# A change to a kernel

A Trainium2 kernel in Tile. Each change is traced through the code before it is run; then its result is given, and at the end why.

## The inputs

From the reference program:

~~~python
kernel_name = 'mk_metaformer_d2_conv_nchw128_0a6681'
~~~

The reference program's inputs, by name, type and shape:

~~~text
x: float32 [2, 128, 64, 64]
L0_conv_b1_offw: float32 [2, 128, 1, 1]
L0_conv_b1_offb: float32 [2]
L0_conv_b1_modw: float32 [1, 128, 1, 1]
L0_conv_b1_modb: float32 [1]
L0_conv_b1_regw: float32 [256, 128, 1, 1]
L0_conv_b1_gng: float32 [256]
L0_conv_b1_gnb: float32 [256]
L0_conv_b2_offw: float32 [2, 128, 1, 1]
L0_conv_b2_offb: float32 [2]
L0_conv_b2_modw: float32 [1, 128, 1, 1]
L0_conv_b2_modb: float32 [1]
L0_conv_b2_regw: float32 [256, 128, 1, 1]
L0_conv_b2_gng: float32 [256]
L0_conv_b2_gnb: float32 [256]
L0_conv_b3_offw: float32 [18, 128, 3, 3]
L0_conv_b3_offb: float32 [18]
L0_conv_b3_modw: float32 [9, 128, 3, 3]
L0_conv_b3_modb: float32 [9]
L0_conv_b3_regw: float32 [256, 128, 3, 3]
L0_conv_b3_gng: float32 [256]
L0_conv_b3_gnb: float32 [256]
L0_conv_b4_offw: float32 [98, 128, 7, 7]
L0_conv_b4_offb: float32 [98]
L0_conv_b4_modw: float32 [49, 128, 7, 7]
L0_conv_b4_modb: float32 [49]
L0_conv_b4_regw: float32 [256, 128, 7, 7]
L0_conv_b4_gng: float32 [256]
L0_conv_b4_gnb: float32 [256]
L0_conv_pool_w: float32 [256, 128, 1, 1]
L0_conv_pool_gng: float32 [256]
L0_conv_pool_gnb: float32 [256]
L0_conv_fuse_w: float32 [128, 1280, 1, 1]
L0_conv_fuse_gng: float32 [128]
L0_conv_fuse_gnb: float32 [128]
L0_ffn_router_w: float32 [128, 8]
L0_ffn_router_b: float32 [8]
L0_ffn_expert_w: float32 [8, 128, 128]
L0_ffn_expert_b: float32 [8, 128]
L1_conv_in_proj_w: float32 [512, 128]
L1_conv_dwconv_w: float32 [512, 1, 5, 5]
L1_conv_conv1d_w: float32 [256, 1, 4]
L1_conv_conv1d_b: float32 [256]
L1_conv_x_proj_w: float32 [40, 256]
L1_conv_dt_proj_w: float32 [256, 8]
L1_conv_dt_proj_b: float32 [256]
L1_conv_A_log: float32 [256, 16]
L1_conv_D: float32 [256]
L1_conv_out_proj_w: float32 [128, 256]
L1_conv_ca_fc1_w: float32 [16, 256]
L1_conv_ca_fc2_w: float32 [256, 16]
L1_conv_sa_conv_w: float32 [1, 2, 7]
L1_ffn_gate_w: float32 [64, 128]
L1_ffn_gate_b: float32 [64]
L1_ffn_weight1: float32 [64, 129, 512]
L1_ffn_weight2: float32 [64, 513, 128]
~~~

## The kernel

This version passes the check below. Parts that the changes do not touch are left out, as marked.

~~~python
import functools
from collections import deque
from contextlib import ExitStack
from itertools import chain
import concourse.bass as bass
import concourse.tile as tile
from concourse import mybir
from concourse._compat import with_exitstack
F32 = mybir.dt.float32
I32 = mybir.dt.int32
AF = mybir.ActivationFunctionType
ALU = mybir.AluOpType
AX = mybir.AxisListType
PSUM = bass.MemoryType.PSUM
ET = mybir.EngineType
DRAM = bass.MemoryType.DRAM
P = 128
B = 2
C = 128
H = W = 64
N = H * W
NT = N // P
GT = 4
OT = 2
# ... lines 25 to 27 left out
NG = NT // GT
BRANCH = [(1, 0), (1, 0), (3, 1), (7, 3)]
TAPS = [(j, ky, kx, p) for j, (k, p) in enumerate(BRANCH) for ky in range(k) for kx in range(k)]
NTAP = len(TAPS)
FIRST = [0, 1, 2, 11]
NO = 3 * NTAP
TW = H + 3
E0 = 8
E1 = 64
HID = 512
DS = 16
# ... lines 39 to 46 left out
XR, XC = 14, 35
# ... lines 48 to 55 left out
class Env:
    def __init__(self, tc, ctx, d):
        self.tc, self.nc, self.d = tc, tc.nc, d
        cp = ctx.enter_context(tc.tile_pool(name="const", bufs=1))
# ... lines 60 to 74 left out
def token_norm_gen(env, pool, tag, src, dst, eps):
# ... lines 76 to 79 left out
    for j in range(GT):
        nc.vector.bn_stats(st[:, j, :], src[:, j, :])
        nc.vector.bn_aggr(mv[:, j, :], st[:, j, :])
    yield from rstd_gen(nc, rs, mv[:, :, 1], eps)
    for j in range(GT):
        nc.vector.tensor_scalar(
            dst[:, j, :], src[:, j, :], mv[:, j, 0:1], rs[:, j : j + 1], ALU.subtract, ALU.mult
# ... lines 87 to 89 left out
    for _ in token_norm_gen(*args):
        pass
def transpose4(nc, ident, ps, srcs):
    for j, s in enumerate(srcs):
        nc.tensor.transpose(ps[:, j, :], s, ident)
def group_coefs_gen(env, pool, pp, mv, gamma, beta, gm, k, eps, tag):
# ... lines 96 to 98 left out
    ps = pp.tile([P, 2, k], F32, name=tag + "_ps", tag="m")
    nc.vector.tensor_copy(m, mv[:, :, 0])
    nc.tensor.matmul(ps[:, 0, :], gm, m, start=True, stop=True)
    for _ in range(4):
        yield
    nc.vector.tensor_copy(mg, ps[:, 0, :])
# ... lines 105 to 107 left out
    nc.tensor.matmul(ps[:, 1, :], gm, d, start=True, stop=True)
    for _ in range(4):
        yield
    nc.vector.tensor_copy(v, ps[:, 1, :])
# ... lines 112 to 117 left out
class Side:
# ... lines 119 to 122 left out
    def step(self):
        while self.todo:
            try:
                return next(self.todo[0]) or SMALL
            except StopIteration:
                self.todo.popleft()
        return 0.0
    def drain(self):
        while self.todo:
            self.step()
def mixed(gens, n):
    todo, live = deque(gens), deque()
    while todo or live:
        if todo and len(live) < n:
            live.append(todo.popleft())
        gen = live.popleft()
        try:
            weight = next(gen)
            live.append(gen)
            yield weight
        except StopIteration:
            pass
def together(gens, n):
    for _ in mixed(gens, n):
        pass
class L0Conv:
    def __init__(self, env, ctx, x1):
        tc, nc, d = env.tc, env.nc, env.d
        self.env, self.x1 = env, x1
        pool = lambda name, bufs, **kw: ctx.enter_context(tc.tile_pool(name=name, bufs=bufs, **kw))
        wp = pool("l0w", 1)
        self.dp = pool("l0d", 1, space=DRAM)
        self.gn = wp.tile([P, 2, 10], F32, name="gn")
        self.gnf = wp.tile([P, 2], F32, name="gnf")
        self.stats = [wp.tile([P, 8, NG, 6], F32, name=f"stats{b}") for b in range(B)]
        self.xm = [wp.tile([P, 1], F32, name=f"xm{b}") for b in range(B)]
        self.table = [self.dp.tile([TW * TW, 4 * C], F32, name=f"table{b}", tag=f"table{b}") for b in range(B)]
        self.yd = [self.dp.tile([8, P, N], F32, name=f"yd{b}", tag=f"yd{b}") for b in range(B)]
        self.xp = [self.dp.tile([P, H + 6, W + 6], F32, name=f"xp{b}", tag=f"xp{b}") for b in range(B)]
        self.fd = [self.dp.tile([P, N], F32, name=f"fd{b}", tag=f"fd{b}") for b in range(B)]
        dram = lambda name, shape, dt: self.dp.tile(shape, dt, name=name, tag=name)
        self.w4d = {(1, g): dram(f"w4d{g}", [P, GT, NTAP, 4], F32) for g in range(NG)}
        self.idxd = {(1, g): dram(f"idxd{g}", [P, GT, NTAP], I32) for g in range(NG)}
        self.normed = set()
    def open_offsets(self, pool):
# ... lines 168 to 177 left out
        self.xsum = wp.tile([P, NG], F32, name="xsum")
        self.sp = pool("l0n", 1)
        self.op = pool("l0o", 1)
    def load_weights(self):
# ... lines 182 to 190 left out
        for r, at in ((0, 0), (2, 26)):
            src = d["wout"][:, at : at + 14, :].rearrange("p (y x) o -> p y x o", y=2)
            for c, x, n in ((0, 0, 2), (5, 2, 3), (2, 5, 2)):
                for y in range(2):
                    load(wa[:, r + y, c : c + n, :], src[:, y, x : x + n, :])
        load(self.obias, d["obias"].partition_broadcast(P))
        base, row = d["c_base"], OT * 2 * NTAP
        for il in range(4):
            own = self.base[il * 32 : (il + 1) * 32]
            at = base.offset + (il % 2) * 2 * NTAP
            load(own[:, 0:2, :], bass.AP(base.tensor, at, [[0, 32], [W * row, 2], [1, NTAP]]))
            at = base.offset + NTAP
            load(own[:, 2:4, :], bass.AP(base.tensor, at, [[2 * row, 32], [row, 2], [1, NTAP]]))
# ... lines 204 to 226 left out
        self.env.nc.sync.dma_start(out=self.regw[c], in_=self.env.d["regw"][:, c * CH : (c + 1) * CH, :])
    def zero_table(self, b):
# ... lines 229 to 231 left out
        for y in (0, TW - 2):
            to = flat[y * P * n : (y + 2) * P * n].rearrange("(t p n) -> p t n", t=2, p=P)
            nc.sync.dma_start(out=to, in_=z[:, :n].unsqueeze(1).to_broadcast([P, 2, n]))
        yield
        to = bass.AP(flat.tensor, flat.offset + (2 * TW - 2) * 4 * C, [[TW * 4 * C, H], [4 * C, 4], [1, 4 * C]])
        nc.sync.dma_start(out=to, in_=z[:H, :].unsqueeze(1).to_broadcast([H, 4, 4 * C]))
        yield
        for y in (0, 3 + H):
# ... lines 240 to 242 left out
    def norm(self, b, pp, tag):
        yield from self.zero_table(b)
        yield from mixed([self.norm_group(b, g, self.sp, pp, tag, slack=2) for g in range(NG)], 2)
        yield from self.norm_end(b)
    def norm_group(self, b, g, sp, pp, tag, xc=None, xn=None, slack=0):
        env, nc = self.env, self.env.nc
# ... lines 249 to 259 left out
        nc.scalar.copy(xn, pt)
        for _ in range(2 + slack):
# ... lines 262 to 265 left out
        at = self.padc[g % 2][:, :, 3 : 3 + W]
        nc.scalar.copy(at, pb.rearrange("p j (y x) -> p (j y) x", x=W))
        for dy in range(2):
            for dx in range(2):
                q = 2 * dy + dx
                to = tab[2 - dy : 2 - dy + H, 2 - dx : 2 - dx + W, q * C : (q + 1) * C]
                to = to.rearrange("(t two) x c -> two x t c", two=2)
                for yl in range(2):
                    nc.sync.dma_start(
                        out=to[yl][:, g * GT : (g + 1) * GT, :], in_=xn[yl * W : (yl + 1) * W, :, :]
                    )
        nc.scalar.dma_start(out=xp[:, 3 + 8 * g : 11 + 8 * g, :], in_=self.padc[g % 2])
        for _ in range(2 + slack):
            yield
        nc.vector.tensor_reduce(self.xsum[:, g : g + 1], at, AX.XY, ALU.add)
        yield
    def norm_end(self, b):
        nc = self.env.nc
        xm = self.xm[b]
        nc.vector.tensor_reduce(xm, self.xsum, AX.X, ALU.add)
# ... lines 286 to 288 left out
    def offset_stream(self, runs, ahead=None):
# ... lines 290 to 292 left out
        def piece():
            nonlocal arith
            if todo:
# ... lines 296 to 298 left out
                else:
                    todo.popleft()
# ... lines 301 to 307 left out
        for b, g, dst in runs:
            while not (ahead or b in self.normed):
# ... lines 310 to 326 left out
            for fill in FILLS:
                self.p_f.rotate(-1)
                po = self.p_f[0].tile([P, 2, NO], F32, name="po")
                for i, name in enumerate(fill):
# ... lines 331 to 343 left out
        while todo:
            yield from piece()
        for _ in arith:
# ... lines 347 to 350 left out
        self.env.nc.sync.dma_start(out=stage, in_=self.xp[b][:, y0 : y0 + XR, :])
        return stage
    def across(self, stage):
        nc = self.env.nc
        even, odd = stage[:, :, 0::2], stage[:, :, 1::2]
        nc.scalar.copy(self.xd[:, 1], odd)
# ... lines 357 to 366 left out
    def windows(self, name):
# ... lines 368 to 372 left out
        if a == "o":
            src = view(self.xd, k * XR * XC + XC, [(1, n), (2 * XC, r), (1, 32)])
        else:
            src = view(self.yd0 if a == "d" else self.yd1, k * r * XC, [(1, n), (XC, r), (1, 32)])
        self.env.nc.scalar.copy(t, src)
        return t
    def products(self, po, name, wins):
# ... lines 380 to 390 left out
        taps = [(m, n, u, v) for m, u in enumerate(STREAMS[a]) for n, v in enumerate(STREAMS[b])]
# ... lines 392 to 394 left out
        for i, (m, n, u, v) in enumerate(taps):
            r = rank(u, v)
            at = 33 if r == 0 else 6 if r == 1 and i else 0
            todo.append(
                functools.partial(
                    nc.tensor.matmul,
                    po[:, at:],
                    win(m, n),
                    weights(u, v)[:, 6:] if at == 6 else weights(u, v),
# ... lines 404 to 408 left out
    def combine(self, fill, po, run, g, idx, w4, store):
        nc = self.env.nc
        two = lambda ap: ap.unsqueeze(1).to_broadcast([P, 2, NO])
# ... lines 412 to 416 left out
        def new(other):
            run["raw"] = self.op.tile([P, OT, NO], F32, name="raw")
            add(run["raw"], run["to"], two(other))
        def first():
            run["to"] = self.op.tile([P, OT, NO], F32, name="to")
            add(run["to"], two(one(0)), two(self.obias))
            add(run["to"][:, 0, :], run["to"][:, 0, :], one(1))
        def second():
            add(run["to"][:, 1, :], run["to"][:, 1, :], one(0))
# ... lines 426 to 436 left out
    def corners(self, y0, py, raw, idx, w4, store):
        nc, sp = self.env.nc, self.op
        yxm = sp.tile([P, 3, OT, NTAP], F32, name="yxm")
        for i, (k, _) in enumerate(BRANCH):
            o, n = 3 * FIRST[i], k * k
            for s in range(3):
                src = raw[:, :, o + s * n : o + (s + 1) * n]
                dst = yxm[:, s, :, FIRST[i] : FIRST[i] + n]
                if s == 0:
                    bs = self.base[:, py : py + 1, FIRST[i] : FIRST[i] + n].to_broadcast([P, OT, n])
                    nc.vector.scalar_tensor_tensor(dst, bs, float(y0), src, ALU.add, ALU.add)
                elif s == 1:
                    nc.vector.tensor_tensor(dst, self.base[:, 2:4, FIRST[i] : FIRST[i] + n], src, ALU.add)
                else:
                    nc.scalar.activation(dst, src, AF.Sigmoid)
            if i % 2:
                yield
        pos = yxm[:, 0:2, :, :].rearrange("p s j t -> p (s j t)")
        nc.vector.tensor_scalar(pos, pos, -2.0, H + 0.5, ALU.max, ALU.min)
# ... lines 456 to 460 left out
        nc.vector.tensor_copy(ii, pos)
        nc.vector.tensor_copy(fl, ii)
        yield
        nc.vector.tensor_tensor(up, fl, pos, ALU.is_gt)
        nc.vector.tensor_tensor(fl, fl, up, ALU.subtract)
        yield
        nc.vector.tensor_tensor(fr, pos, fl, ALU.subtract)
# ... lines 468 to 500 left out
    def run(self, build, after):
        env, tc, nc = self.env, self.env.tc, self.env.nc
        pools = lambda ctx: lambda name, bufs, **kw: ctx.enter_context(tc.tile_pool(name=name, bufs=bufs, **kw))
        with ExitStack() as ctx:
# ... lines 505 to 509 left out
            self.pending, self.held = [], deque()
# ... lines 511 to 518 left out
            with (
                tc.tile_pool(name="nrm", bufs=3) as sp,
                tc.tile_pool(name="nrmp", bufs=4, space=PSUM) as pp,
            ):
                xs = []
                for g in range(NG):
# ... lines 525 to 532 left out
                own = lambda g: xn[:, g % GT, :].rearrange("p (j c) -> p j c", c=C)
                norms = [self.norm_group(0, g, sp, pp, "nrm", x, own(g)) for g, x in enumerate(xs)]
# ... lines 535 to 538 left out
                others.add(mixed(norms[2:], 3))
# ... lines 540 to 542 left out
                while others.todo:
# ... lines 544 to 554 left out
            self.pending = [(n, functools.partial(self.load_chunk, c)) for n, c in ((1, 1), (3, 2))]
# ... lines 556 to 563 left out
            rest.add(self.norm(1, p_m, "misc"), more(), build)
            ahead = {}
            def runs():
                for g in range(1, NG):
# ... lines 568 to 570 left out
                yield 1, NG - 1, None
            conv.add(self.offset_stream(runs()))
            for g in range(NG):
# ... lines 574 to 579 left out
            side = ctx.enter_context(tc.tile_pool(name="l0ps", bufs=2, space=PSUM))
            rest.add(after(0, side))
            cur = self.load_group(1, 0)
            for g in range(NG):
                nxt = self.load_group(1, g + 1) if g + 1 < NG else None
# ... lines 585 to 592 left out
    def gather(self, b, v, idx, t, tiles):
        for j in tiles:
            self.env.nc.gpsimd.indirect_dma_start(
# ... lines 596 to 598 left out
                in_offset=bass.IndirectOffsetOnAxis(ap=idx[:, j, t : t + 1], axis=0),
            )
    def sample(self, b, g, idx, w4, conv, rest, pace, after):
        env, nc = self.env, self.env.nc
# ... lines 603 to 616 left out
        if not self.held:
            self.held.append(fetch(idx, 0))
        for br, (k, _) in enumerate(BRANCH):
            for t in range(FIRST[br], FIRST[br] + k * k):
# ... lines 621 to 624 left out
                if t + 1 < NTAP:
                    self.held.append(fetch(idx, t + 1))
                elif after():
                    self.held.append(fetch(after()[0], 0))
                v = self.held.popleft()
                v4 = v.rearrange("p j (q c) -> p j q c", q=4)
                w = pw[:, :, tw, :].unsqueeze(3).to_broadcast([P, GT, 4, C])
# ... lines 632 to 638 left out
                nc.scalar.copy(st, pt.rearrange("p j t -> p (j t)"))
                self.late.append(functools.partial(self.product, b, g, br, t, st))
                if len(self.late) > 2:
                    self.late.popleft()()
# ... lines 643 to 649 left out
    def product(self, b, g, br, t, st):
        nc = self.env.nc
        self.made[b] += 1
        first, last = t == FIRST[br], t == FIRST[br] + BRANCH[br][0] ** 2 - 1
        if first:
            self.out = [self.p_o.tile([P, 512], F32, name="out") for _ in range(2)]
        for half in range(2):
            nc.tensor.matmul(
# ... lines 658 to 661 left out
                stop=last,
            )
        c = t // CH
        if t % CH == CH - 1 and not (b == B - 1 and g == NG - 1 and c + 3 >= NCH):
            self.pending.append((4, functools.partial(self.load_chunk, (c + 3) % NCH)))
        if last:
            for half in range(2):
                r = 2 * br + half
                ys = self.stp.tile([P, 512], F32, name="ys", bufs=4)
                nc.scalar.copy(ys, self.out[half])
                nc.scalar.dma_start(out=self.yd[b][r, :, g * 512 : (g + 1) * 512], in_=ys)
                self.pending.append((4, functools.partial(nc.vector.bn_stats, self.stats[b][:, r, g, :], ys)))
    def finish(self, b, fp, sp, pp, cs):
        env, nc, d = self.env, self.env.nc, self.env.d
        x1, stats, xm = self.x1[b], self.stats[b], self.xm[b]
        ps = lambda shape, name: pp.tile(shape, F32, name=name, tag="m")
# ... lines 678 to 682 left out
        while self.made[b] < NG * NTAP or self.pending:
# ... lines 684 to 689 left out
        px = ps([P, 2], "px")
# ... lines 691 to 701 left out
        pf = ps([P, 1], "pf")
# ... lines 703 to 716 left out
        for _ in range(3):
            yield
        held = deque()
        for g in range(nk):
# ... lines 721 to 723 left out
            po = ps([P, cs], "pfo")
            for i in range(10):
# ... lines 726 to 733 left out
                if i == 7 and len(held) > 1:
                    held.popleft()()
# ... lines 736 to 738 left out
            held.append(functools.partial(nc.vector.bn_stats, fst[:, g, :], fa[:, :cs]))
        for _ in range(2):
            for _ in range(4):
                yield
            held.popleft()()
# ... lines 744 to 763 left out
        yield from mixed([residual(g) for g in range(NG)], 2)
class L0Ffn:
    def __init__(self, env, dp, wp, gp):
        nc, d = env.nc, env.d
        self.env, self.dp, self.gp = env, dp, gp
# ... lines 769 to 778 left out
    def group(self, b, g, x1, x2, sp, pp):
        env, nc = self.env, self.env.nc
        bank = lambda shape, name: pp.tile(shape, F32, name=name, tag="m")
# ... lines 782 to 787 left out
        pt = bank([P, GT, P], "pt")
        transpose4(nc, env.ident, pt, [xc[:, j, :] for j in range(GT)])
        nc.scalar.copy(xt, pt)
        for _ in range(2 + more):
            yield
        xn = sp.tile([P, GT, C], F32, name="xn")
        yield from token_norm_gen(env, sp, "n1", xt, xn, 1e-5)
        pb = bank([P, GT, P], "pb")
        transpose4(nc, env.ident, pb, [xn[:, j, :] for j in range(GT)])
        xnt = sp.tile([P, GT, P], F32, name="xnt")
        nc.scalar.copy(xnt, pb)
        yield
        pl = bank([P, GT, E0], "pl")
        for j in range(GT):
            nc.tensor.matmul(pl[:, j, :], xnt[:, j, :], self.rw, start=True, stop=True)
        for _ in range(2 + more):
            yield
        big = [P, GT, E0, E0]
        lg = sp.tile([P, GT, E0], F32, name="lg")
        nc.vector.tensor_tensor(lg, pl, self.rb.unsqueeze(1).to_broadcast([P, GT, E0]), ALU.add)
        s1 = sp.tile([P, GT], F32, name="s1")
        nc.vector.tensor_reduce(s1, lg, AX.X, ALU.max)
        nc.vector.tensor_tensor(lg, lg, s1.unsqueeze(2).to_broadcast([P, GT, E0]), ALU.subtract)
        nc.scalar.activation(lg, lg, AF.Exp)
        yield
        yield
        nc.vector.tensor_reduce(s1, lg, AX.X, ALU.add)
        nc.vector.reciprocal(s1, s1)
        nc.vector.tensor_tensor(lg, lg, s1.unsqueeze(2).to_broadcast([P, GT, E0]), ALU.mult)
        mine = lg.unsqueeze(3).to_broadcast(big)
        other = lg.unsqueeze(2).to_broadcast(big)
        gt = sp.tile(big, F32, name="gt")
        eq = sp.tile(big, F32, name="eq")
        nc.vector.tensor_tensor(gt, other, mine, ALU.is_gt)
        yield
        nc.vector.tensor_tensor(eq, other, mine, ALU.is_equal)
        nc.vector.tensor_tensor(eq, eq, self.tri.unsqueeze(1).to_broadcast(big), ALU.mult)
        nc.vector.tensor_tensor(gt, gt, eq, ALU.add)
        rank = sp.tile([P, GT, E0], F32, name="rank")
        nc.vector.tensor_reduce(rank, gt, AX.X, ALU.add)
        yield
        gate = sp.tile([P, GT, E0], F32, name="gate")
        nc.vector.scalar_tensor_tensor(gate, rank, 1.5, lg, ALU.is_lt, ALU.mult)
        nc.vector.tensor_reduce(s1, gate, AX.X, ALU.add)
        nc.vector.reciprocal(s1, s1)
        nc.vector.tensor_tensor(gate, gate, s1.unsqueeze(2).to_broadcast([P, GT, E0]), ALU.mult)
        yield
        pg = bank([E0, GT, P], "pg")
        for j in range(GT):
            nc.tensor.transpose(pg[:, j, :], gate[:, j, :], env.ident)
        gtr = sp.tile([E0, GT, P], F32, name="gtr")
        nc.scalar.copy(gtr, pg)
        gd = self.dp.tile([E0, 512], F32, name=f"gd{b}_{g}", tag=f"gd{b}_{g}")
        nc.scalar.dma_start(out=gd, in_=gtr.rearrange("e j t -> e (j t)"))
        gb = sp.tile([P, E0, 512], F32, name="gb")
        nc.sync.dma_start(out=gb, in_=gd.partition_broadcast(P))
        for _ in range(3 + 4 * more):
            yield 0.2
        flat = xnt.rearrange("p j t -> p (j t)").unsqueeze(1)
        h = E0 - self.gp
        if self.gp:
            nc.gpsimd.tensor_tensor(gb[:, h:, :], gb[:, h:, :], flat.to_broadcast([P, E0 - h, 512]), ALU.mult)
        for e in range(0, h, 2):
            nc.vector.tensor_tensor(
                gb[:, e : e + 2, :], gb[:, e : e + 2, :], flat.to_broadcast([P, 2, 512]), ALU.mult
            )
            yield
        po = bank([P, GT, C], "po")
        for j in range(GT):
            cut = slice(j * P, (j + 1) * P)
            for e in range(E0):
                nc.tensor.matmul(
                    po[:, j, :], gb[:, e, cut], self.ew[:, e * C : (e + 1) * C], start=e == 0, stop=False
                )
            nc.tensor.matmul(po[:, j, :], gtr[:, j, :], self.eb, start=False, stop=True)
            if j % 2:
                yield
        for _ in range(1 + 2 * more):
            yield
        nc.vector.tensor_tensor(xt, xt, po, ALU.add)
        nc.sync.dma_start(out=x2[:, g * GT : (g + 1) * GT, :], in_=xt)
        yield
PH, PW = 8, 6
KP = (PH + 4) * (PW + 4)
NI, NJ = H // PH, (W + PW - 1) // PW
# ... lines 873 to 909 stand in the diff
        def load(name, shape, src=None):
            t = wp.tile(shape, F32, name="w_" + name)
            nc.sync.dma_start(out=t, in_=d[name] if src is None else src)
            return t
        self.c1w = load("conv1d_w", [P, 2, 4])
        self.c1b = load("conv1d_b", [P, 2])
        self.xpw = load("x_proj_w", [P, 2, 40])
        self.dtb = load("dt_proj_b", [P, 2])
        self.A = load("A_log", [P, 2, DS])
        self.D = load("D", [P, 2])
        self.fc1 = load("ca_fc1_w", [P, 2, 16])
        self.fc2 = load("ca_fc2_w", [16, 256])
        self.saw = load("sa_conv_w", [14, 1])
        yield
        self.sqb = wp.tile([P, len(SQUARES)], F32, name="sqb")
        for i, (_, t, _) in enumerate(SQUARES):
            nc.vector.memset(self.sqb[:, i : i + 1], t)
        nc.scalar.activation(self.A, self.A, AF.Exp)
        nc.vector.tensor_scalar(self.A, self.A, -1.0, None, ALU.mult)
        self.xsd = [self.dp.tile([256, 3 + N], F32, name=f"xsd{b}", tag=f"xsd{b}") for b in range(B)]
        self.zsd = [self.dp.tile([256, N], F32, name=f"zsd{b}", tag=f"zsd{b}") for b in range(B)]
        self.att = [self.dp.tile([2, N + 6], F32, name=f"att{b}", tag=f"att{b}") for b in range(B)]
        self.sad = [self.dp.tile([1, N], F32, name=f"sad{b}", tag=f"sad{b}") for b in range(B)]
        self.w1 = [wp.tile([P, 2, 4], F32, name=f"w1_{b}") for b in range(B)]
        for b in range(B):
            for h in range(2):
                nc.sync.dma_start(out=self.xsd[b][h * P : (h + 1) * P, 0:3], in_=self.env.zero[:, 0:3])
            for s in range(2):
                nc.sync.dma_start(out=self.att[b][s : s + 1, 0:3], in_=self.env.zero[0:1, 0:3])
                nc.sync.dma_start(out=self.att[b][s : s + 1, N + 3 :], in_=self.env.zero[0:1, 0:3])
            yield
    def convs(self, b, sp, pp):
        env, nc, d = self.env, self.env.nc, self.env.d
        bank = lambda shape, name: pp.tile(shape, F32, name=name, tag="m")
        held = deque()
        def later(*todo):
            held.append(todo)
            if len(held) > 2:
                for f in held.popleft():
                    f()
        def last():
            while held:
                for f in held.popleft():
                    f()
# ... lines 954 to 994 stand in the diff
                continue
            x_half = o < 4
            for py in range(PH):
                img = sp.tile([yg, NI, W], F32, name="img", tag="io", bufs=3)
                at = (o + 1) * CG % 256 or 256
                ch = slice(at - yg, at)
                dst = self.xsd[b][ch, 3:] if x_half else self.zsd[b][ch, :]
                dst = dst.rearrange("c (i y x) -> c y i x", y=PH, x=W)[:, py, :, :]
                for x0, nx in ((0, 4), (4, 2)):
                    ps = bank([yg, nx, NPATCH], "ps3")
                    for x in range(nx):
                        nc.tensor.transpose(ps[:, x, :], Y[:, py * PW + x0 + x, :], env.ident[:NPATCH, :NPATCH])
                    nj = NJ if x0 + nx <= W - PW * (NJ - 1) else NJ - 1
                    to = view(img, x0, [(W, NI), (PW, nj), (1, nx)])
                    todo = [copy(to, ps.rearrange("p x (i j) -> p i j x", j=NJ)[:, :, 0:nj, :])]
                    if x0:
                        todo.append(functools.partial(nc.sync.dma_start, out=dst, in_=img))
                    later(*todo)
                    if x0 or b == B - 1:
                        yield 0.45
            yield from last()
            if not x_half:
                nc.vector.tensor_reduce(zst[:, 0, (o - 4) * CG // yg, :], Y, AX.X, ALU.add)
                yield
                nc.vector.tensor_reduce(zst[:, 1, (o - 4) * CG // yg, :], Y, AX.X, ALU.max)
            yield
        yield from mixed([self.position_attention(b, zst, sp, bank), self.channel_attention(b, sp, bank)], 2)
    def norm(self, b, g, hs, sp, bank):
        env, nc = self.env, self.env.nc
        hn = sp.tile([P, GT, C], F32, name="hn", tag="io", bufs=3)
        nc.sync.dma_start(out=hn, in_=self.x2[b][:, g * GT : (g + 1) * GT, :])
        yield
        yield
        yield from token_norm_gen(env, sp, "n2", hn, hn, 1e-6)
        pb = bank([P, GT, P], "pb")
        transpose4(nc, env.ident, pb, [hn[:, j, :] for j in range(GT)])
        yield
        yield
        pb = pb.rearrange("p j (y x) -> p (j y) x", x=W)
        rows = slice(2 + 8 * g, 10 + 8 * g)
        nc.scalar.copy(
            hs[:, 1:NJ, rows, 0:PW].rearrange("p j y x -> p y j x"),
            pb[:, :, 4:W].rearrange("p y (j x) -> p y j x", x=PW),
        )
        nc.scalar.copy(hs[:, 0, rows, 2:PW], pb[:, :, 0:4])
        nc.scalar.copy(hs[:, 0 : NJ - 1, rows, PW : PW + 4], hs[:, 1:NJ, rows, 0:4])
        yield
    def channel_stats(self, b, half, g, st, sp):
        nc = self.env.nc
        xs = sp.tile([P, 512], F32, name="xst", tag="io", bufs=3)
        nc.sync.dma_start(out=xs, in_=self.xsd[b][half * P : (half + 1) * P, 3 + g * 512 : 3 + (g + 1) * 512])
        for _ in range(3):
            yield
        nc.vector.tensor_reduce(st[:, half, 0, g : g + 1], xs, AX.X, ALU.add)
        nc.vector.tensor_reduce(st[:, half, 1, g : g + 1], xs, AX.X, ALU.max)
        yield
    def channel_attention(self, b, sp, bank):
        nc = self.env.nc
        st = sp.tile([P, 2, 2, NG], F32, name="st8", bufs=1)
        yield from mixed([self.channel_stats(b, h, g, st, sp) for h in range(2) for g in range(NG)], 2)
        one = lambda shape, name: sp.tile(shape, F32, name=name, bufs=1)
        amp = one([P, 2, 2], "amp")
        for half in range(2):
            nc.vector.tensor_reduce(amp[:, half, 0:1], st[:, half, 0, :], AX.X, ALU.add)
            nc.vector.tensor_reduce(amp[:, half, 1:2], st[:, half, 1, :], AX.X, ALU.max)
            nc.vector.tensor_scalar(amp[:, half, 0:1], amp[:, half, 0:1], 1.0 / N, None, ALU.mult)
        yield
        p1 = bank([16, 2], "p1")
        for half in range(2):
            nc.tensor.matmul(p1, self.fc1[:, half, :], amp[:, half, :], start=half == 0, stop=half == 1)
        r1, r2 = one([16, 2], "r1"), one([16, 2], "r2")
        nc.scalar.activation(r1, p1, AF.Sigmoid)
        nc.vector.tensor_tensor(r2, r1, p1, ALU.mult)
        yield
        p2 = bank([P, 2, 2], "p2")
        for half in range(2):
            nc.tensor.matmul(p2[:, half, :], self.fc2[:, half * P : (half + 1) * P], r2, start=True, stop=True)
        ca = one([P, 2], "ca")
        nc.vector.tensor_reduce(ca, p2, AX.X, ALU.add)
        nc.scalar.activation(ca, ca, AF.Sigmoid)
        nc.vector.tensor_tensor(self.w1[b], self.c1w, ca.unsqueeze(2).to_broadcast([P, 2, 4]), ALU.mult)
        yield
    def position_attention(self, b, zst, sp, bank):
        nc = self.env.nc
        zz = sp.tile([NPATCH, 2, NPOS], F32, name="zz", bufs=1)
        for s, op in enumerate((ALU.add, ALU.max)):
            nc.vector.tensor_reduce(zz[:, s, :], zst[:, s, :, :].rearrange("p o s -> p s o"), AX.X, op)
# ... lines 1082 to 1084 left out
        last = W - PW * (NJ - 1)
        for s in range(2):
            img = att[s, 3 : 3 + N].rearrange("(i y x) -> i y x", y=PH, x=W)
            for i in range(NI):
                src = zz[NJ * i : NJ * (i + 1), s, :].rearrange("p (y x) -> p y x", x=PW)
                nc.sync.dma_start(
                    out=img[i, :, 0 : W - last].rearrange("y (j x) -> j y x", x=PW), in_=src[0 : NJ - 1, :, :]
                )
                nc.sync.dma_start(out=img[i, :, W - last :].unsqueeze(0), in_=src[NJ - 1 : NJ, :, 0:last])
                if i % 2:
                    yield
        for _ in range(6):
            yield 0.25
        yield from mixed([self.position_weights(b, g, sp, bank) for g in range(NG)], 3)
    def position_weights(self, b, g, sp, bank):
        nc, att = self.env.nc, self.att[b]
        sh = sp.tile([14, 512], F32, name="sh14", tag="io", bufs=3)
        for s in range(2):
            nc.sync.dma_start(
                out=sh[7 * s : 7 * s + 7, :],
                in_=bass.AP(att.tensor, att.offset + s * (N + 6) + g * 512, [[1, 7], [1, 512]]),
# ... lines 1106 to 1108 left out
        pa = bank([1, 512], "pa")
# ... lines 1110 to 1114 left out
    def prepare(self, b, k, sp, pp, res):
        env, nc = self.env, self.env.nc
        l0 = k * LC
        bank = lambda shape, name: pp.tile(shape, F32, name=name, tag="m")
# ... lines 1119 to 1160 left out
        px = bank([40, LC], "px")
# ... lines 1162 to 1165 left out
        nc.scalar.copy(xd, px)
        bc = self.dp.tile([DS, 2, LC], F32, name=f"bc{b}_{k}", tag=f"bc{b}_{k}")
# ... lines 1168 to 1173 left out
        for h in halves:
            pd.append(bank([P, LC], "pd"))
# ... lines 1176 to 1189 left out
        for i, (sc, _, add) in enumerate(SQUARES):
# ... lines 1191 to 1206 left out
    def scan(self, sp, ps, pp, rest, ahead):
        env, nc = self.env, self.env.nc
# ... lines 1209 to 1219 left out
        for _ in gen:
# ... lines 1221 to 1228 left out
        def decay(u):
            if u < len(units):
                k, n, half = units[u]
                das[u] = ps.tile([P, LC], F32, name="da", bufs=3)
                dl = pieces[k]["dl"][:, half, :]
                nc.scalar.activation(das[u], dl, AF.Exp, scale=self.A[:, half, n : n + 1])
        def fetch(i):
            for i in range(len(bcb), i + 1):
                k, n = divmod(i, DS)
# ... lines 1238 to 1241 left out
        adds, py = deque(), {}
        def add(k, half, by, what, first, last):
            if first:
                py[k, half] = ps.tile([P, LC], F32, name=f"py{half}", tag=f"py{half}", bufs=1)
            nc.tensor.matmul(py[k, half], by, what, start=first, stop=last)
# ... lines 1247 to 1254 left out
        for u, (k, n, half) in enumerate(units):
# ... lines 1256 to 1258 left out
            last = n == DS - 2 and half == 0
            if last and k == NK - 1:
# ... lines 1261 to 1270 left out
            if last:
# ... lines 1272 to 1274 left out
            if keep:
                nc.scalar.copy(*keep)
# ... lines 1277 to 1283 left out
            while adds and adds[0][0] <= u:
                add(*adds.popleft()[1:])
# ... lines 1286 to 1288 left out
            while credit > 0 and rest.todo:
                credit -= rest.step()
        while adds:
            add(*adds.popleft()[1:])
        for _ in project(B * NK - 1):
# ... lines 1294 to 1319 left out
    def run(self, after, ahead):
        tc = self.env.tc
        with (
            tc.tile_pool(name="scs", bufs=2) as sp,
            tc.tile_pool(name="scp", bufs=2, space=PSUM) as ps,
            tc.tile_pool(name="scm", bufs=3, space=PSUM) as pp,
        ):
# ... lines 1327 to 1332 left out
            self.scan(sp, ps, pp, rest, ahead)
EC = 4
EQ = 16
NHC = HID // P
EARLY = 9
LATE = 4
class L1Ffn:
    def __init__(self, env, ctx):
        self.env, self.ctx = env, ctx
        self.early, self.w1 = None, []
    def fetch(self, pool):
        c = len(self.w1)
        w1 = pool.tile([P, EC, HID], F32, name="wt")
        src = self.env.d["weight1"][c * EC : (c + 1) * EC, 0:C, :].rearrange("e p h -> p e h")
        self.env.nc.sync.dma_start(out=w1, in_=src)
        self.w1.append(w1)
    def ahead(self):
        if self.early is None:
            self.early = self.ctx.enter_context(self.env.tc.tile_pool(name="f1x", bufs=EARLY, side="right"))
        if len(self.w1) < EARLY:
            self.fetch(self.early)
    def run(self, x3, out):
        tc, nc, d = self.env.tc, self.env.nc, self.env.d
        env = self.env
        with ExitStack() as ctx:
            wp = ctx.enter_context(tc.tile_pool(name="f1w", bufs=1))
            late = ctx.enter_context(tc.tile_pool(name="f1y", bufs=LATE))
# ... lines 1360 to 1364 left out
            pq = ctx.enter_context(tc.tile_pool(name="f1q", bufs=1, space=PSUM))
            pd = pq.tile([P, P], F32, name="pd")
            self.gate(x3, G, s1, pd, late)
            hp = ctx.enter_context(tc.tile_pool(name="f1h", bufs=1))
            ob = [hp.tile([P, P], F32, name=f"ob{b}") for b in range(B)]
            ip = ctx.enter_context(tc.tile_pool(name="f1i", bufs=6))
            x3t = {}
            work = [(b, g) for b in range(B) for g in range(NG)]
# ... lines 1373 to 1378 left out
            with (
                tc.tile_pool(name="f1o", bufs=3) as sp,
                tc.tile_pool(name="f1op", bufs=4, space=PSUM) as pp,
            ):
                for i, (b, g) in enumerate(work):
# ... lines 1384 to 1395 left out
    def gate(self, x3, G, s1, pd, late):
        env, tc, nc, d = self.env, self.env.tc, self.env.nc, self.env.d
        with (
            tc.tile_pool(name="f1r", bufs=1) as rp,
            tc.tile_pool(name="f1s", bufs=2) as sp,
            tc.tile_pool(name="f1p", bufs=2, space=PSUM) as pp,
        ):
            xn = rp.tile([P, NT, B, C], F32, name="xn")
            for g in range(NG):
# ... lines 1405 to 1417 left out
            mx = rp.tile([P, NG], F32, name="mx")
            def largest(g):
                nc.vector.tensor_reduce(mx[:, g : g + 1], lg[:, g * 512 : (g + 1) * 512], AX.X, ALU.max)
            for g in range(NG):
                pl = pp.tile([P, 512], F32, name="pl")
                for b in range(B):
# ... lines 1424 to 1428 left out
                    nc.scalar.copy(xnt, pb.rearrange("p j t -> p (j t)"))
# ... lines 1430 to 1435 left out
            largest(NG - 1)
            m8 = rp.tile([P, 8], F32, name="m8")
            nc.vector.tensor_reduce(s1, mx, AX.X, ALU.max)
# ... lines 1439 to 1445 left out
            for g in range(NG):
# ... lines 1447 to 1463 left out
            for b in range(B):
                own = slice(b * E1, (b + 1) * E1)
                nc.vector.tensor_copy(rows[own, :], pw[own, b, :])
            nc.tensor.transpose(pd, rows, env.ident)
    def experts(self, hp, pd, ob, w2b, late, then):
        env, tc, nc, d = self.env, self.env.tc, self.env.nc, self.env.d
        K = E1 // EQ
        R = P // EQ
        own = hp.tile([P, E1, P], F32, name="own")
        for q in range(K):
            (nc.vector if q % 2 else nc.gpsimd).memset(own[:, q * EQ : (q + 1) * EQ, :], 0.0)
        w1b = hp.tile([P, K, HID], F32, name="w1b")
        for q in range(K):
            nc.scalar.dma_start(
                out=w1b[:, q, :],
                in_=d["weight1"][q * EQ : (q + 1) * EQ, C, :].unsqueeze(1).to_broadcast([EQ, R, HID]),
# ... lines 1480 to 1482 left out
        for q in range(K):
            for c in range(NHC):
                to = view(pick, (q * NHC + c) * P + q * EQ, [(E1, B), (1, EQ)])
                nc.gpsimd.tensor_copy(to, view(env.ident, c * B, [(1, B), (R, EQ)]))
        for q in range(K):
            for b in range(B):
                to = view(own, q * EQ * P + b, [(P + R, EQ)])
                nc.vector.tensor_copy(to, pd[:, b * E1 + q * EQ : b * E1 + (q + 1) * EQ])
        with (
            tc.tile_pool(name="f1b", bufs=2) as bp,
            tc.tile_pool(name="f1hp", bufs=2, space=PSUM) as pp,
            tc.tile_pool(name="f1op1", bufs=1, space=PSUM) as po,
        ):
            w2 = {}
            def load(c):
                pool = self.early if c < EARLY else late
                w2[c] = pool.tile([P, EC, NHC, C], F32, name="wt")
                src = d["weight2"][c * EC : (c + 1) * EC, 0:HID, :].rearrange("e (p h) o -> p e h o", h=NHC)
                nc.sync.dma_start(out=w2[c], in_=src)
            for c in range(EARLY + LATE, E1 // EC):
                self.fetch(self.early if c % 2 else late)
            for q in range(K):
                ph = pp.tile([P, HID], F32, name="ph")
                for e in range(EQ):
                    w = self.w1[(q * EQ + e) // EC]
                    nc.tensor.matmul(
                        ph, own[:, q * EQ + e, :], w[:, e % EC, :], start=e == 0, stop=e == EQ - 1
                    )
                hs = bp.tile([P, HID], F32, name="hs")
                nc.vector.tensor_tensor(hs, ph, w1b[:, q, :], ALU.add)
                nc.scalar.activation(hs, hs, AF.Gelu)
                pt = pp.tile([P, NHC, P], F32, name="pt")
                for c in range(NHC):
                    nc.tensor.transpose(pt[:, c, :], view(hs, c, [(NHC, P)]), env.ident)
                to = view(own, q * EQ * P, [(P + R, EQ), (B, NHC), (1, B)])
                nc.vector.tensor_copy(to, view(pt, 0, [(R, EQ), (P, NHC), (1, B)]))
# ... lines 1519 to 1522 left out
            for q in range(K):
                ph = pp.tile([P, NHC, C], F32, name="ph")
                for e in range(EQ):
                    w = w2[(q * EQ + e) // EC]
                    nc.tensor.matmul(
                        ph.rearrange("p h o -> p (h o)"),
                        own[:, q * EQ + e, :],
# ... lines 1530 to 1534 left out
                nc.scalar.copy(os, ph)
# ... lines 1536 to 1544 left out
def metaformer_kernel(ctx: ExitStack, tc: tile.TileContext, d: dict, out: bass.AP):
    env = Env(tc, ctx, d)
    dp = ctx.enter_context(tc.tile_pool(name="x", bufs=1, space=DRAM))
    tile_d = lambda shape, name: [dp.tile(shape, F32, name=f"{name}{b}", tag=f"{name}{b}") for b in range(B)]
    x1 = tile_d([P, N], "x1_")
    x2, x3 = tile_d([P, NT, C], "x2_"), tile_d([P, NT, C], "x3_")
    keep = ctx.enter_context(tc.tile_pool(name="keep", bufs=1))
    last = L1Ffn(env, ctx)
    with tc.manual_schedule(engines={ET.PE, ET.DVE, ET.Activation, ET.Pool, ET.SP}), ExitStack() as l0:
        mixer = L1Conv(env, dp, keep, x2, x3)
        def after(b, pp):
            first = b == 0
            with tc.tile_pool(name=f"fin{b}", bufs=1) as sp:
                yield from conv.finish(b, sp, sp, pp, 256)
            with tc.tile_pool(name=f"f0w{b}", bufs=1) as wp, tc.tile_pool(name=f"f0s{b}", bufs=2) as sp:
                ffn = L0Ffn(env, dp, wp, 0 if first else E0 // 2)
                yield from mixed([ffn.group(b, g, x1[b], x2[b], sp, pp) for g in range(NG)], 2)
            with tc.tile_pool(name=f"cv{b}", bufs=2) as sp:
                yield from mixer.convs(b, sp, pp)
        conv = L0Conv(env, l0, x1)
        conv.run(chain(mixer.constants(), position_matrices(env, mixer.pos)), after)
        mixer.run(functools.partial(after, 1), last.ahead)
    last.run(x3, out)
def _layout(i):
# ... lines 1569 to 1572 left out
    for j, (k, _) in enumerate(BRANCH):
# ... lines 1574 to 1582 left out
    d["regw"] = np.concatenate(
        [a[f"L0_conv_b{j + 1}_regw"].reshape(256, C, k * k).transpose(1, 2, 0) for j, (k, _) in enumerate(BRANCH)], 1
# ... lines 1585 to 1598 left out
    d["in_proj_w"] = a["L1_conv_in_proj_w"].T
# ... lines 1600 to 1618 left out
        same = part[:, None] // n == part[None, :] // n
        d[f"c_gm{n}"] = same.astype(np.float32) / n
    base = np.empty((P, OT, 2, NTAP), np.float32)
    for t, (_, ky, kx, pad) in enumerate(TAPS):
# ... lines 1623 to 1627 left out
def kernel(**inputs):
# ... lines 1629 to 1642 left out
    return r.results[0]["out_dram"].reshape(B, C, H, W)
~~~

## The check

Each version is built for the chip and then run in the instruction-level simulator with its race detector on. The run must end, and the outputs must be finite and agree with the reference within bounds. A version can fail by a data race, a semaphore race, a deadlock, NaN or inf, wrong values, a read of memory that it has not written, or a refusal by the build. The simulator fills memory that was never written with NaN and refuses most reads of bytes that still belong to an earlier tile. Tile gives a tile its slot at its first write; tiles of one tag take their slots in the order in which the code first writes them, while other ready work may be reordered; a deadlock over slots is found when the kernel is built.

## Change 1, to the kernel above

~~~diff
--- before.py
+++ after.py
@@ -873,37 +873,39 @@
 NPATCH = NI * NJ
 NPOS = PH * PW
 CG = 64
+TG = 32
+SR = PH + 4
 SMALL = 0.11
-TB = 1
 AHEAD = 3
 BCB = 5
 def view(ap, offset, dims):
     return bass.AP(ap.tensor, ap.offset + offset, [list(ap.ap[0])] + [list(x) for x in dims])
 def position_matrices(env, pos):
     nc, w = env.nc, env.d["dwconv_w"]
-    n = KP * NPOS * CG
+    n = KP * NPOS * TG
     flat = pos.rearrange("o p s c -> o p (s c)")
-    for o in range(512 // CG):
-        for at in range(0, NPOS * CG, 512):
+    for o in range(512 // TG):
+        for at in range(0, NPOS * TG, 512):
             nc.sync.dma_start(out=flat[o, :, at : at + 512], in_=env.zero[:KP, :512])
-            if at % 1024:
-                yield
+        yield
     for t in range(25):
         dy, dx = divmod(t, 5)
-        for o in range(512 // CG):
+        for o in range(512 // TG):
             to = bass.AP(
                 pos.tensor,
-                pos.offset + o * n + (dy * (PW + 4) + dx) * NPOS * CG,
-                [[((PW + 4) * NPOS + PW) * CG, PH], [(NPOS + 1) * CG, PW], [1, CG]],
+                pos.offset + o * n + (dy * (PW + 4) + dx) * NPOS * TG,
+                [[((PW + 4) * NPOS + PW) * TG, PH], [(NPOS + 1) * TG, PW], [1, TG]],
             )
-            src = w[t : t + 1, o * CG : (o + 1) * CG].unsqueeze(1).to_broadcast([1, PW, CG])
-            nc.sync.dma_start(out=to, in_=src.to_broadcast([PH, PW, CG]))
-            yield
+            src = w[t : t + 1, o * TG : (o + 1) * TG].unsqueeze(1).to_broadcast([1, PW, TG])
+            nc.sync.dma_start(out=to, in_=src.to_broadcast([PH, PW, TG]))
+            if o % 2:
+                yield
 class L1Conv:
     def __init__(self, env, dp, wp, x2, x3):
         nc, d = env.nc, env.d
         self.env, self.dp, self.x2, self.x3 = env, dp, x2, x3
-        self.pos = dp.tile([512 // CG, KP, NPOS, CG], F32, name="pos")
+        self.pos = dp.tile([512 // TG, KP, NPOS, TG], F32, name="pos")
+        self.strips = [dp.tile([NJ, (H + 4) * (PW + 4), 512], F32, name=f"xz{b}", tag=f"xz{b}") for b in range(B)]
         self.wp = wp
     def constants(self):
         nc, d, wp = self.env.nc, self.env.d, self.wp
@@ -954,41 +956,85 @@
                 yield 0.3
             yield
         copy = lambda out, in_: functools.partial(nc.scalar.copy, out, in_)
-        ipw = sp.tile([P, 512], F32, name="ipw", bufs=1)
-        nc.sync.dma_start(out=ipw, in_=d["in_proj_w"])
-        hs = sp.tile([P, NJ, H + 4, PW + 4], F32, name="hs", bufs=1)
+        def room():
+            while len(held) > 1 and b == 0:
+                for f in held.popleft():
+                    f()
+        strip, X = self.strips[b], {}
+        def columns(o, j):
+            if j == 0:
+                X[o] = sp.tile([KP, NPATCH, CG], F32, name="X", bufs=2)
+            src = bass.AP(
+                strip.tensor,
+                strip.offset + j * (H + 4) * (PW + 4) * 512 + o * CG,
+                [[512, KP], [PH * (PW + 4) * 512, NI], [1, CG]],
+            )
+            nc.sync.dma_start(out=X[o].rearrange("p (i j) c -> p i j c", j=NJ)[:, :, j, :], in_=src)
+        with self.env.tc.tile_pool(name=f"ca{b}", bufs=1) as ap:
+            ipw = ap.tile([P, 512], F32, name="ipw")
+            nc.sync.dma_start(out=ipw, in_=d["in_proj_w"])
+            hs = ap.tile([P, NJ, H + 4, PW + 4], F32, name="hs")
+            for j in range(NJ):
+                nc.vector.memset(hs[:, j, :, :], 0.0)
+                if j % 4 == 3:
+                    yield
+            yield
+            yield from mixed([self.norm(b, g, hs, sp, bank) for g in range(NG)], 2)
+            for j in range(NJ):
+                for a, y in enumerate(range(0, H + 4, SR)):
+                    n = min(SR, H + 4 - y) * (PW + 4)
+                    ps = bank([KP, 512], "ps1")
+                    own = hs[:, j, y : min(y + SR, H + 4), :].rearrange("p y x -> p (y x)")
+                    nc.tensor.matmul(ps[:n, :], own, ipw, start=True, stop=True)
+                    xz = ap.tile([KP, 512], F32, name="xz", bufs=3)
+                    to = strip[j, y * (PW + 4) : y * (PW + 4) + n, :]
+                    later(copy(xz[:n, :], ps[:n, :]), functools.partial(nc.scalar.dma_start, out=to, in_=xz[:n, :]))
+                    if a == 5 and j:
+                        columns(0, j - 1)
+                    yield 0.4
+            yield from last()
+        with self.env.tc.tile_pool(name=f"cb{b}", bufs=1) as yp:
+            yield from self.patches(b, sp, yp, bank, room, later, last, copy, columns, X)
+    def patches(self, b, sp, yp, bank, room, later, last, copy, columns, X):
+        env, nc, d = self.env, self.env.nc, self.env.d
+        tm = {}
+        def matrices(q):
+            if q < 512 // TG:
+                tm[q] = yp.tile([KP, NPOS, TG], F32, name="tm", bufs=3)
+                nc.sync.dma_start(out=tm[q], in_=self.pos[q])
+        for q in range(3):
+            matrices(q)
+        for _ in range(2):
+            yield 0.4
+        columns(0, NJ - 1)
+        yield 0.4
         for j in range(NJ):
-            nc.vector.memset(hs[:, j, :, :], 0.0)
+            columns(1, j)
             if j % 4 == 3:
-                yield
-        yield
-        yield from mixed([self.norm(b, g, hs, sp, bank) for g in range(NG)], 2)
+                yield 0.4
+        yield 0.4
         yg = CG if b == 0 else 2 * CG
         zst = sp.tile([NPATCH, 2, 256 // yg, NPOS], F32, name="zst", bufs=1)
         for o in range(512 // CG):
             ch = o * CG % yg
             if ch == 0:
-                Y = sp.tile([NPATCH, NPOS, yg], F32, name="Y", bufs=1)
-            tm = sp.tile([KP, NPOS, CG], F32, name="tm", bufs=TB)
-            nc.sync.dma_start(out=tm, in_=self.pos[o])
-            X = sp.tile([KP, CG, NPATCH], F32, name="X", bufs=1)
-            own = ipw[:, o * CG : (o + 1) * CG]
-            for p0 in range(0, NPATCH, 8):
-                ps = bank([KP, 8, CG], "ps1")
-                for k in range(8):
-                    i, j = divmod(p0 + k, NJ)
-                    patch = hs[:, j, PH * i : PH * i + PH + 4, :].rearrange("p y x -> p (y x)")
-                    nc.tensor.matmul(ps[:, k, :], patch, own, start=True, stop=True)
-                later(copy(X[:, :, p0 : p0 + 8], ps.rearrange("p k c -> p c k")))
-                yield 0.65
-            yield from last()
+                Y = yp.tile([NPATCH, NPOS, yg], F32, name="Y")
             for c0 in range(0, CG, 8):
+                room()
                 ps = bank([NPATCH, 8, NPOS], "ps2")
+                q = (o * CG + c0) // TG
                 for c in range(8):
+                    if c == 4 and b == 0:
+                        yield
                     nc.tensor.matmul(
-                        ps[:, c, :], X[:, c0 + c, :], tm[:, :, c0 + c], start=True, stop=True
+                        ps[:, c, :], X[o][:, :, c0 + c], tm[q][:, :, c0 % TG + c], start=True, stop=True
                     )
                 later(copy(Y[:, :, ch + c0 : ch + c0 + 8], ps.rearrange("p c s -> p s c")))
+                if c0 % TG == 0 and q:
+                    matrices(q + 2)
+                if c0 == 0 and o and o + 1 < 512 // CG:
+                    for j in range(NJ):
+                        columns(o + 1, j)
                 yield 0.45
             yield from last()
             if ch + CG < yg:
~~~

### Trace

1. Hunks in order.
 - Constants: `TG = 32` and `SR = 12` are added, `TB` goes.
 - `position_matrices`: the DRAM tile `pos` becomes [16, 120, 48, 32], with fewer yields per DMA.
 - `L1Conv.__init__`: DRAM tiles `strips[b]`, [11, 680, 512].
 - `convs`: `ipw` and `hs` move to pool `ca{b}`. The projection is done per strip into `ps1` [120, 512], copied to `xz` (3 slots), sent to DRAM on the ScalarE queue, and read back by `columns` into `X` (tag X, 2 slots, [120, 88, 64]).
 - `patches`: pool `cb{b}` holds `tm` (3 slots, [120, 48, 32]) and `Y` (1 slot). `room()` and a yield in mid-bank are new.

2. `pos` addressing. NPOS*TG = 1536, so `at` takes 0, 512, 1024, and three DMAs of 512 zeros cover a row exactly. n = 120*1536 = 184320 is one o-block. For (py, px, dy, dx) the row is (py+dy)*10+px+dx and the position is py*6+px. The py step is (10*48+6)*32 and the px step 49*32, matching the two strides. For t=24, o=15 the start is 15n + 44*1536; py=7, px=5 adds row 75 (119 in all, the last row) and position 47. In bounds. Source channels are o*32 to o*32+31, and 16*32 = 512. Zero and tap writes overlap, both on tracked DRAM bytes through `pos.tensor`, and in zero-first order. `build` is added to `rest` ahead of `after(0, side)`, and `Side.step` runs `todo[0]` to its end, so all taps are issued before `matrices(0)`.

3. Strip projection. y = 0, 12, ..., 60 gives a = 0..5; n = 120 five times, then min(12, 8)*10 = 80. Rows end at 600+80 = 680, the full strip. `own` is a contiguous slice of `hs` with [128, 120] columns; `ipw` is [128, 512]. The output is 512 fp32, one bank, partitions 0 to n-1, within the one-bank limit. The `xz` copy reads only `ps[:n]`, and the DMA sends only `xz[:n]`. No unwritten byte is read. `hs` is memset for every j before the norms fill it, so the borders project to 0 as before.

4. Does `columns(0, j - 1)` precede its strip's writes? At j=1, a=5, `later` has just been called; `held` keeps the last two entries, those of j=1, a=4 and 5. All six writes of j=0 have therefore been issued. `columns(0, 10)` and every `columns(1, j)` come after `yield from last()`. The reads are on another queue from the writes, and queues give no order, but both sides name the same DRAM tile, so Tile puts the completion wait in.

5. `columns` indices. Source row p + 80*i reaches 119 + 560 = 679, inside the strip. Patch (i, j) begins at padded row 8i, i.e. strip row 80i, with 12 rows of 10: the same order as the removed `hs[:, j, PH*i : PH*i+PH+4, :]`. The destination is `(i j)` with index i*11+j, as the old `divmod(p0 + k, NJ)`. Shapes are [120, 8, 64] on both sides, and the partition is dim 0 alone. All 88 patches are written once j has run 0..10.

6. `X` slots. X[0] and X[1] fill both. At o=1, c0=0, `columns(2, ...)` takes X[0]'s slot; X[0]'s last reader was issued at o=0, c0=56. At o=6, X[7] takes X[5]'s slot, whose readers are issued; o=7 loads nothing. Every X[o] exists before its use: o=0 and 1 in advance, o=2 at o=1.

7. `tm` slots. `matrices(0..2)` fill three. q = (64o+c0)//32. At q=1, c0=32, `matrices(3)` takes tm[0]'s slot, after q=0's four groups. At q=2, `matrices(4)` takes tm[1]. At q=13, `matrices(15)`; q=14 asks for 16 and is stopped by `if q < 512 // TG`. The column index `c0 % TG + c` is at most 24+7 = 31. No group of 8 channels straddles a matrix.

8. PSUM slots with b=0, where `side` has 2. The strip loop calls no `room()`: is that a deadlock? Trip 2's matmul needs trip 0's bank, whose copy is still in `held`. `later` issues that copy directly after the matmul, with no yield between. Everything ahead of it on ScalarE was issued before the matmul and needs only earlier PE work; the copy itself needs only trip 0's matmul. So PE waits and ScalarE proceeds: no cycle.

9. The `ps2` group is different: `if c == 4 and b == 0: yield` lets foreign PE and ScalarE work in between the first matmul and `later`. If the first matmul waited on an unissued copy, foreign ScalarE work needing PE work behind it would close a cycle. `room()` runs first and leaves at most one entry in `held`. One unissued bank plus the new one makes two slots, so the first matmul waits only on an issued copy. Before o=0 and after each `ps3` stretch, `last()` empties `held`. With b=1 there are 3 slots and no mid yield. Each matmul in the bank has start and stop, so its bank-wide bit clear hurts no open sum.

10. `xz` slots. Copy and DMA leave `held` together, so the fourth copy waits on the first DMA, already issued. The in-order ScalarE queue can reach it. `Y`: the single slot is first rewritten by a copy issued after the previous transposes and, for z halves, the reductions. No cycle there.

11. Names and scope. In `patches`, `bank`, `room`, `later`, `last`, `copy`, `columns` and `X` are parameters; `env`, `nc`, `d` are set. `held` is reached only through the closures. The tail, with `img` and the attention generators, needs nothing left behind in `convs`. Tiles of `ca{b}` are last used before `last()` ends, and the pool closes after it; `cb{b}` opens next, in nested order. Reuse of those bytes is tracked.

12. Space per partition.
 - Old b=0: ipw 2048 + hs 29920 + tm 12288 + X 22528 + Y 12288 = 79072.
 - New b=0: X 45056 plus the larger of 38112 (ipw, hs, three `xz`) and 30720, i.e. 83168: up 4096.
 - b=1: old 91360; new 45056 + 24576 + 18432 = 88064, less.
 
 The pools beside `cv0` are partly left out, so the b=0 total cannot be formed. This is the one open place.

13. Operand legality. `X[o][:, :, c0 + c]` is [120, 88] stationary with step 64, `tm[q][:, :, k]` is [120, 48] moving with step 32, and both start at partition 0. The output [88, 48] sits in a 1536-byte tile, inside a bank. The DMAs touch only SBUF and DRAM.

14. Weighing. No certain fault was found. The riskiest new access is the read-back of strips by `columns(0, j - 1)`, closed by `if a == 5 and j:` together with a `held` of at most two. The mid-bank yield is closed by `room()`. What remains is the b=0 growth of 4 KiB against an unseen total. The forecast is a pass, with a refusal for space as the leading alternative.

Verdict before the run: it passes the check (chance of passing: 82 in 100).

### Result

The version passed the check. It also gave the right result on a Trainium2 chip.

## Why change 1 passed

A near version deadlocked:

~~~text
DeadlockException: Deadlock detected!
Tile ps2_27505 (needed by I-27506, InstMatmult from kernel.py::1024) is waiting for a slot of tag 'm' of pool 'l0ps' (bufs=2); all of that tag's slots are held by ps2_27421, ps2_27469.
Tile v_27689 (needed by I-27692, InstDMACopy from kernel.py::595) is waiting for a slot of tag 'v' (without tag= or offset=, a tile's tag is its name) of pool 'l0v' (bufs=6); all of that tag's slots are held by v_27474, v_27510, v_27545, v_27580, v_27617, v_27652.
[cut]
~~~

From that version to this one:

~~~diff
--- before.py
+++ after.py
@@ -957,4 +957,8 @@
             yield
         copy = lambda out, in_: functools.partial(nc.scalar.copy, out, in_)
+        def room():
+            while len(held) > 1 and b == 0:
+                for f in held.popleft():
+                    f()
         strip, X = self.strips[b], {}
         def columns(o, j):
@@ -991,6 +995,6 @@
             yield from last()
         with self.env.tc.tile_pool(name=f"cb{b}", bufs=1) as yp:
-            yield from self.patches(b, sp, yp, bank, later, last, copy, columns, X)
-    def patches(self, b, sp, yp, bank, later, last, copy, columns, X):
+            yield from self.patches(b, sp, yp, bank, room, later, last, copy, columns, X)
+    def patches(self, b, sp, yp, bank, room, later, last, copy, columns, X):
         env, nc, d = self.env, self.env.nc, self.env.d
         tm = {}
@@ -1017,4 +1021,5 @@
                 Y = yp.tile([NPATCH, NPOS, yg], F32, name="Y")
             for c0 in range(0, CG, 8):
+                room()
                 ps = bank([NPATCH, 8, NPOS], "ps2")
                 q = (o * CG + c0) // TG
~~~

The riskiest place is the `ps2` group for b == 0. The two-slot pool `side` (`name="l0ps", bufs=2`) supplies its banks, and `if c == 4 and b == 0: yield` lets foreign work in after four of eight matmuls.

`later` issues an evacuation only when `len(held) > 2`. Without `room()`, two groups can therefore leave both slots filled while both copies are still in `held`. The third group's first matmul then needs a slot whose copy is issued only after its eighth. The yield puts other instructions of the manual schedule ahead of that copy.

The near version shows this: `ps2_27505` waits for tag 'm', whose slots are held by `ps2_27421` and `ps2_27469`. A gather tile `v_27689` waits as well, with six `v` tiles outstanding. Likely the foreign ScalarE work ahead of the missing copy needs PE work queued behind I-27506; the cut message does not print that link.

`room()` stands before `ps = bank([NPATCH, 8, NPOS], "ps2")` and drains `held` to one entry. The matmul then waits only on a copy already issued. The deciding rule comes from the code and the message: under the manual schedule, the copy that frees a slot must be issued before foreign ScalarE work that needs PE work behind the waiting matmul can come between it and the matmul that waits for the slot. The strip loop needs no `room()`, because no yield stands between its matmul and `later`.

The trace in hindsight. Step 9 decided it: it named the mid-bank yield, the two slots and the one entry that `room()` leaves. Step 8 rightly kept the strip loop apart. The recounts agree: 184320 elements per o-block, strip rows ending at 680, matrix column at most 31, 79072 against 83168 bytes for b=0, and 91360 against 88064 for b=1. Step 12's open doubt, 4096 bytes more beside unseen pools, is settled by the pass. Step 9's three slots for b=1 rested on left-out lines that hand the pool to `after`. Step 2's order of `build` before `after(0, side)` is printed, though the body of `more()` is not.

To carry over. When a yield is put inside a PSUM group under a manual schedule, count the evacuations still deferred at the group's first matmul. Keep them fewer than the slots of that tag, so that the slot it waits for has its copy already issued.
